# A change to a kernel

A Trainium2 kernel in Tile for eight cores. Each change is traced through the code before it is run; then its result is given, and at the end why.

## The inputs

From the reference program:

~~~python
kernel_name = 'mk_macaron_d1_jaxref_r8_c5fa5e'
_drawn_inputs = setup_float32
def setup_float32(seed: int=0):
    np.random.seed(seed)
    _w = jnp.asarray
    def _L0_attn_setup():
        import jax, jax.numpy as jnp
        import numpy as np
        import math
        T = 0.28
        EPS = 1e-06
        D_MODEL = 128
        N_HEADS = 16
        D_K = D_MODEL // N_HEADS
        def compute_radius(t, epsilon):
            raw = math.sqrt(4.0 * t * math.log(1.0 / epsilon))
            return max(int(math.ceil(raw * 2.0)), 1)
        RADIUS = compute_radius(T, EPS)
        WIN = RADIUS + 1
        key = jax.random.key(0)
        ks = jax.random.split(key, 5)
        B, S = (2, 512)
        x = jax.random.normal(ks[0], (B, S, D_MODEL), dtype=jnp.float32)
        scale = 1.0 / math.sqrt(D_MODEL)
        Wq = jax.random.normal(ks[1], (D_MODEL, D_MODEL), dtype=jnp.float32) * scale
        Wk = jax.random.normal(ks[2], (D_MODEL, D_MODEL), dtype=jnp.float32) * scale
        Wv = jax.random.normal(ks[3], (D_MODEL, D_MODEL), dtype=jnp.float32) * scale
        Wo = jax.random.normal(ks[4], (D_MODEL, D_MODEL), dtype=jnp.float32) * scale
        return {'x': x, 'Wq': Wq, 'Wk': Wk, 'Wv': Wv, 'Wo': Wo}
    _L0_attn_in = _L0_attn_setup()
    def _L0_ffn_setup():
        import jax, jax.numpy as jnp
        import numpy as np
        D = 128
        H = 512
        E = 8
        K = 2
        B, S = (4, 256)
        key = jax.random.key(0)
        ks = jax.random.split(key, 8)
        def lin(k, fan_in, shape):
            bound = 1.0 / np.sqrt(fan_in)
            return jax.random.uniform(k, shape, jnp.float32, -bound, bound)
        return {'x': jax.random.normal(ks[0], (B, S, D), jnp.float32), 'Wg': lin(ks[1], D, (D, E)), 'bg': lin(ks[2], D, (E,)), 'W1': lin(ks[3], D, (E, D, H)), 'b1': lin(ks[4], D, (E, H)), 'W2': lin(ks[5], H, (E, H, D)), 'b2': lin(ks[6], H, (E, D))}
    _L0_ffn_in = _L0_ffn_setup()
    _d = {'L0_attn_x': _L0_attn_in['x'], 'L0_attn_Wq': _L0_attn_in['Wq'], 'L0_attn_Wk': _L0_attn_in['Wk'], 'L0_attn_Wv': _L0_attn_in['Wv'], 'L0_attn_Wo': _L0_attn_in['Wo'], 'L0_ffn_Wg': _L0_ffn_in['Wg'], 'L0_ffn_bg': _L0_ffn_in['bg'], 'L0_ffn_W1': _L0_ffn_in['W1'], 'L0_ffn_b1': _L0_ffn_in['b1'], 'L0_ffn_W2': _L0_ffn_in['W2'], 'L0_ffn_b2': _L0_ffn_in['b2']}
    _x0 = _d['L0_attn_x']
    _d['L0_attn_x'] = jax.random.normal(jax.random.fold_in(jax.random.key(0), 1), (32, 256, 128), dtype=_x0.dtype)
    del _x0
    return _d
def setup_float32(seed=0):
    import zlib
    import numpy as np
    out = dict(_drawn_inputs(seed))
    spreads = {}
    factors = {'L0_ffn_bg': 4.247, 'L0_ffn_b1': 8.0, 'L0_ffn_b2': 6.171}
    for name, (base, spread) in spreads.items():
        noise = np.random.default_rng([zlib.crc32(name.encode()), seed]).standard_normal(out[name].shape)
        drawn = base * np.exp(spread * noise) if base else spread * noise
        out[name] = jnp.asarray(drawn.astype(out[name].dtype))
    for name, factor in factors.items():
        out[name] = (out[name] * factor).astype(out[name].dtype)
    return out
def setup_inputs():
    return {k: jnp.asarray(v).astype(jnp.bfloat16) for k, v in setup_float32(0).items()}
~~~

## The kernel

This version passes the check below.

~~~python
import numpy as np
import ml_dtypes
from contextlib import ExitStack
from concourse import mybir
import concourse.bass as bass
from concourse.ap import AP
F32 = mybir.dt.float32
BF = mybir.dt.bfloat16
AF = mybir.ActivationFunctionType
OP = mybir.AluOpType
AX = mybir.AxisListType
NE, H, D, W = 8, 512, 128, 9
G, T, P = 4, 2, 128
S = 256
EPS = 1e-5
INV2T = 1.0 / (2.0 * 0.28)
FIRST = (-1, -1, 0.5, 1, 2.5, 3)
REST = (3, 3.5, 4, 4.5, 6, 7.5, 9.5, 10, 10.5, 11)
ATTN = (2, 3, 4.5, 5, 5.5, 8, 11, 12, 12.5, 13, 13.5, 14, 14.5, 15, 15.5, 16.5, 17, 18, 19.5, 20, 20.5, 22, 23.5, 24)
HOLD = (1, 3)
def input_shard_spec():
    return {"L0_attn_x": (("core_a", "core_b", "hbm"), None, None)}
def _consts():
    bf = ml_dtypes.bfloat16
    d = np.arange(128)
    sel = np.zeros((128, 2, 32), np.float32)
    selt = np.zeros((128, 8, 128), np.float32)
    for c in range(8):
        sel[d, c % 2, 16 * (c % 2) + d // 8] = 1.0
        selt[16 * c + d // 8, c, d] = 1.0
    mask = np.zeros((128, W, 8), np.float32)
    for j in range(W):
        for t in range(8):
            if t + j < 8:
                mask[0:16, j, t] = -1e30
    rest = np.concatenate([sel.reshape(128, 64), mask.reshape(128, 72), selt.reshape(128, 1024)], 1)
    return np.eye(128, dtype=np.float32).astype(bf), rest.astype(bf)
def kernel(tc, ins, outs):
    nc = tc.nc
    id_np, rest_np = _consts()
    id_d, rest_d = nc.inline_tensor(id_np, name="c_id"), nc.inline_tensor(rest_np, name="c_rest")
    with ExitStack() as es:
        cst = es.enter_context(tc.sbuf_pool(name="cst", bufs=1))
        wk = es.enter_context(tc.sbuf_pool(name="wk", bufs=2))
        xtp = es.enter_context(tc.sbuf_pool(name="xtp", bufs=5))
        gk = es.enter_context(tc.sbuf_pool(name="gk", bufs=3))
        bk = es.enter_context(tc.sbuf_pool(name="bk", bufs=5))
        hp = es.enter_context(tc.sbuf_pool(name="hp", bufs=6))
        ph = es.enter_context(tc.psum_pool(name="ph", bufs=3))
        py = es.enter_context(tc.psum_pool(name="py", bufs=2))
        pf = es.enter_context(tc.psum_pool(name="pf", bufs=1))
        pa = es.enter_context(tc.psum_pool(name="pa", bufs=2))
        nc.scalar.preload_act_table(AF.Gelu)
        warm = cst.tile([P, 512], BF, name="warm")
        nc.vector.memset(warm[:], 0.0)
        mhalf = cst.tile([P, 3 * T], F32, name="mhalf")
        nc.vector.memset(mhalf[:], -0.5)
        x0 = cst.tile([P, T, D], BF, name="x0")
        x123 = cst.tile([P, G - 1, T, D], BF, name="x123")
        xs = [x0[:]] + [x123[:, g] for g in range(G - 1)]
        xv = ins["L0_attn_x"][:, :, :].flatten_outer_dims().rearrange("(g p t) d -> p g t d", g=G, p=P)
        w1r = cst.tile([P, NE, H], BF, name="w1r")
        w1b = cst.tile([P, NE, H], BF, name="w1b")
        w1f = cst.tile([P, NE, H], BF, name="w1f")
        w2 = cst.tile([P, NE, 4, D], BF, name="w2")
        ident = cst.tile([P, P], BF, name="ident")
        rest = cst.tile([P, 64 + 72 + 1024], BF, name="rest")
        sel = rest[:, 0:64].rearrange("p (c j) -> p c j", c=2)
        mask = rest[:, 64:136].rearrange("p (c j) -> p c j", c=W)
        selt = rest[:, 136:1160].rearrange("p (c j) -> p c j", c=8)
        wgr = cst.tile([P, NE], BF, name="wgr")
        wgb = cst.tile([P, NE], BF, name="wgb")
        wgh = cst.tile([P, NE], BF, name="wgh")
        wgl = cst.tile([P, NE], BF, name="wgl")
        b2f = cst.tile([P, 3, T, D], BF, name="b2f")
        wqkvo = [cst.tile([P, D], BF, name=n) for n in ("Wq", "Wk", "Wv", "Wo")]
        wq, wk_, wv, wo = wqkvo
        W1, W2 = ins["L0_ffn_W1"], ins["L0_ffn_W2"]
        nc.gpsimd.dma_start(out=w1f[127:128, :, :], in_=ins["L0_ffn_b1"][:, :].rearrange("(o e) h -> o e h", o=1))
        nc.vector.memset(wgl[:], 0.0)
        nc.gpsimd.dma_start(out=wgh[127:128, :], in_=ins["L0_ffn_bg"][:].rearrange("(o e) -> o e", o=1))
        nc.sync.dma_start(out=x0[:], in_=xv[:, 0])
        nc.scalar.dma_start(out=ident[:], in_=id_d[:, :])
        nc.scalar.dma_start(out=wgr[:], in_=ins["L0_ffn_Wg"][:, :])
        nc.scalar.dma_start(out=wgb[:], in_=ins["L0_ffn_Wg"][127, :].partition_broadcast(P))
        for i, (lo, n) in enumerate(((0, 1), (1, 1), (2, 2), (4, 2), (6, 2))):
            hi = lo + n
            nc.sync.dma_start(out=w1r[:, lo:hi], in_=W1[lo:hi, :, :].rearrange("e d h -> d e h"))
            nc.sync.dma_start(out=w1b[:, lo:hi], in_=W1[lo:hi, 127, :].partition_broadcast(P))
            nc.sync.dma_start(out=w2[:, lo:hi], in_=W2[lo:hi, :, :].rearrange("e (p c) d -> p e c d", c=4))
            if i == 2:
                nc.sync.dma_start(out=x123[:], in_=xv[:, 1:G])
        for n, w_ in zip(("Wq", "Wk", "Wv", "Wo"), wqkvo):
            nc.sync.dma_start(out=w_[:], in_=ins["L0_attn_" + n][:, :])
        nc.sync.dma_start(out=rest[:], in_=rest_d[:, :])
        def load_b2():
            nc.gpsimd.memset(b2f[:], 0.0)
            for i in range(3):
                for t in range(T):
                    r0 = 8 * (T * i + t)
                    nc.gpsimd.dma_start(out=b2f[r0:r0 + 8, i, t, :], in_=ins["L0_ffn_b2"][:, :])
        xnf = []
        kvpad = []
        gtp = []
        for g in range(G):
            xn = cst.tile([P, T, D], BF, name=f"xnf{g}")
            nc.vector.memset(xn[:, :, 127:128], 1.0)
            xnf.append(xn)
            k = cst.tile([P, 2, 264], BF, name=f"kp{g}")
            v = cst.tile([P, 264], BF, name=f"vp{g}")
            nc.vector.memset(k[:, 0, 0:8], 0.0)
            nc.vector.memset(v[:, 0:8], 0.0)
            kvpad.append((k, v))
        for i in range(2):
            gp = cst.tile([P, P], BF, name=f"gtp{i}")
            nc.vector.memset(gp[:], 0.0)
            gtp.append(gp)
        def win(tile_, off, *dims):
            a = tile_[:, off:off + 1]
            return AP(a.tensor, a.offset, [list(a.ap[0])] + [list(d_) for d_ in dims])
        wgd = cst.tile([P, NE], F32, name="wgd")
        def fold_wg():
            nc.vector.tensor_tensor(wgd[:], wgr[:], wgb[:], op=OP.subtract)
            nc.vector.tensor_copy(wgh[0:127, :], wgd[0:127, :])
            nc.vector.tensor_tensor(wgl[0:127, :], wgd[0:127, :], wgh[0:127, :], op=OP.subtract)
        folded = set()
        def fold_w1(e):
            if e not in folded:
                folded.add(e)
                nc.vector.tensor_tensor(w1f[0:127, e], w1r[0:127, e], w1b[0:127, e], op=OP.subtract)
        rs_i = []
        def layernorm(x, tag, xn, nd, pool, mid=None):
            st = wk.tile([P, T, 6], F32, name="st" + tag)
            mv = wk.tile([P, T, 2], F32, name="mv" + tag)
            for t in range(T):
                nc.vector.bn_stats(st[:, t, :], x[:, t, :])
            for t in range(T):
                nc.vector.bn_aggr(mv[:, t, :], st[:, t, :])
            ve = wk.tile([P, T], F32, name="ve" + tag)
            nc.vector.tensor_scalar(ve[:], mv[:, :, 1], EPS, None, op0=OP.add)
            rs = wk.tile([P, T], F32, name="rs" + tag)
            rs_i.append(nc.gpsimd.tensor_tensor(rs[:], ve[:], mhalf[:, 0:T], op=OP.pow).ins)
            if mid is not None:
                mid()
            yield
            for t in range(T):
                nc.vector.tensor_scalar(xn[:, t, 0:nd], x[:, t, 0:nd], mv[:, t, 0:1], rs[:, t:t + 1],
                                        op0=OP.subtract, op1=OP.mult)
            return pool.tile([P, T, P], BF, name="pt", tag="pf" if pool is pf else "pa")
        def ffn_norm(x, g, mid=None):
            pt = yield from layernorm(x, "f", xnf[g], D - 1, pf, mid)
            yield
            for t in range(T):
                nc.tensor.transpose(pt[:, t, :], xnf[g][:, t, :], ident[:])
            xnT = xtp.tile([P, T, P], BF, name="xnT")
            state["first"] = nc.vector.tensor_copy(xnT[:], pt[:]).ins
            return xnT
        gcount = [0]
        def ffn_gates(xl, xnTs, idx):
            n = len(xl)
            nt = n * T
            pl = pf.tile([P, nt, NE], F32, name="pl", tag="pf")
            for t in range(nt):
                for i in range(2):
                    nc.tensor.matmul(pl[:, t, :], lhsT=xnTs[t // T][:, t % T, :], rhs=(wgh, wgl)[i][:],
                                     start=(i == 0), stop=(i == 1))
            lg0 = gk.tile([P, nt, NE], F32, name="lg0")
            nc.vector.tensor_copy(lg0[:], pl[:])
            top = gk.tile([P, nt, 8], F32, name="top")
            for t in range(nt):
                nc.vector.max(top[:, t, :], lg0[:, t, :])
            lg = gk.tile([P, nt, NE], F32, name="lg")
            nc.vector.tensor_tensor(lg[:], lg0[:], top[:, :, 0:1].to_broadcast([P, nt, NE]), op=OP.subtract)
            th = gk.tile([P, nt, NE], F32, name="th")
            nc.scalar.activation(th[:], lg[:], AF.Tanh, scale=0.5)
            ge = gk.tile([P, nt, NE], F32, name="ge")
            nc.vector.tensor_tensor(ge[:], lg0[:], top[:, :, 1:2].to_broadcast([P, nt, NE]), op=OP.is_ge)
            yield
            den = gk.tile([P, nt, NE], F32, name="den")
            nc.vector.tensor_scalar(den[:], th[:], -1.0, 1.0, op0=OP.mult, op1=OP.add)
            nc.vector.reciprocal(den[:], den[:])
            ex = gk.tile([P, nt, NE], F32, name="ex")
            nc.vector.scalar_tensor_tensor(ex[:], th[:], 1.0, den[:], op0=OP.add, op1=OP.mult)
            sm = gk.tile([P, nt], F32, name="sm")
            nc.vector.tensor_reduce(sm[:], ex[:], axis=AX.X, op=OP.add)
            nc.vector.reciprocal(sm[:], sm[:])
            gt = gk.tile([P, nt, NE], F32, name="gt")
            nc.vector.tensor_tensor(ge[:], ge[:], ex[:], op=OP.mult)
            nc.vector.scalar_tensor_tensor(gt[:], ge[:], 0.5, sm[:].unsqueeze(2).to_broadcast([P, nt, NE]),
                                           op0=OP.mult, op1=OP.mult)
            for i in range(n):
                gates[idx[i]] = gt[:, T * i:T * i + T, :]
            gtb = gtp[gcount[0] % 2]
            gcount[0] += 1
            nc.gpsimd.tensor_copy(gtb[:, 0:nt * NE], gt[:].rearrange("p t e -> p (t e)"))
            yield
            pg = pf.tile([P, P], BF, name="pg", tag="pf")
            nc.tensor.transpose(pg[:], gtb[:], ident[:])
            gT = gk.tile([P, P], BF, name="gT")
            nc.vector.tensor_copy(gT[:], pg[:])
            yield
            for i in range(n):
                pb = pf.tile([P, T, D], F32, name="pb", tag="pf")
                nc.tensor.matmul(pb[:].rearrange("p t d -> p (t d)"), lhsT=gT[:],
                                 rhs=b2f[:, i].rearrange("p t d -> p (t d)"), start=True, stop=True)
                base = bk.tile([P, T, D], F32, name="base")
                nc.vector.tensor_tensor(base[:], pb[:], xl[i], op=OP.add)
                bases[idx[i]] = base
                accumulate(idx[i])
                if i < n - 1:
                    yield
        state, gates, bases, xT, hTs, accs, p2s, result = {}, {}, {}, {}, {}, {}, {}, {}
        JOBS = [(i, (0, 1)) for i in range(2 * G - 1)] + [(2 * G - 1, (0,)), (2 * G - 1, (1,))]
        W1OPS, W2OPS = [], []
        for jb, (_, ts) in enumerate(JOBS):
            for e in range(NE):
                W1OPS += [(jb, e, h) for h in range(len(ts))]
                W2OPS += [(jb, e, t) for t in ts]
        def w1_op(jb, e, h):
            k, ts = JOBS[jb]
            n = len(ts)
            if h == 0:
                hTs[jb, e] = hp.tile([P, 4, n * P], BF, name="hT")
            p1 = ph.tile([P, 4 // n, n * P], F32, name="p1")
            src = xT[k][:, ts[0]:ts[0] + n, :].rearrange("d t p -> d (t p)")
            c0 = 4 // n * h
            for c in range(4 // n):
                nc.tensor.matmul(p1[:, c, :], lhsT=w1f[:, e].rearrange("d (m c) -> d m c", c=4)[:, :, c0 + c],
                                 rhs=src, start=True, stop=True)
            nc.scalar.activation(hTs[jb, e][:, c0:c0 + 4 // n, :], p1[:], AF.Gelu)
        pend = {}
        def accumulate(k):
            if k in bases:
                for tmp in pend.pop(k, []):
                    for i in range(2):
                        nc.gpsimd.tensor_tensor(bases[k][:], bases[k][:], tmp[:, i], op=OP.add)
        def w2_op(jb, e, t):
            k, ts = JOBS[jb]
            single = len(ts) == 1
            if t == ts[0] and (single or e % 2 == 0):
                p2s[jb] = py.tile([P, 2, T, D], F32, name="p2")
            p2 = p2s[jb]
            for c in range(4):
                nc.tensor.matmul(p2[:, e % 2, t, :], lhsT=hTs[jb, e][:, c, (t - ts[0]) * P:(t - ts[0] + 1) * P],
                                 rhs=w2[:, e, c, :], start=(c == 0), stop=(c == 3))
            last = e == NE - 1 and t == ts[-1]
            if last:
                res = cst.tile([P, len(ts), D], F32 if k < G else BF, name=f"res{jb}")
                result[jb] = res[:]
            if single:
                base = bases[k]
                nc.vector.scalar_tensor_tensor(res[:, 0, :] if last else base[:, t, :], p2[:, e % 2, t, :],
                                               gates[k][:, t, e:e + 1], base[:, t, :], op0=OP.mult, op1=OP.add)
            if single or e % 2 == 0 or t == 0:
                return last
            gv = gates[k].rearrange("p t e -> p e t")[:, e - 1:e + 1, :].unsqueeze(3).to_broadcast([P, 2, T, D])
            tmp = hp.tile([P, 2, T, D], F32, name="tmp")
            nc.vector.tensor_tensor(tmp[:], p2[:], gv, op=OP.mult)
            if not last:
                pend.setdefault(k, []).append(tmp)
                accumulate(k)
                return False
            base = bases[k]
            eng = nc.vector if k < G else nc.gpsimd
            eng.tensor_tensor(base[:], base[:], tmp[:, 0], op=OP.add)
            eng.tensor_tensor(res[:], base[:], tmp[:, 1], op=OP.add)
            return True
        def attn(x, g):
            xn = wk.tile([P, T, D], BF, name="xna")
            pt = yield from layernorm(x, "a", xn, D, pa)
            yield
            for t in range(T):
                nc.tensor.transpose(pt[:, t, :], xn[:, t, :], ident[:])
            xnT = wk.tile([P, P, T], BF, name="xnTa")
            nc.scalar.activation(xnT[:].rearrange("d p t -> d t p"), pt[:], AF.Copy)
            xf = xnT[:].rearrange("d p t -> d (p t)")
            k, v = kvpad[g]
            yield
            pq = pa.tile([P, 2, S], F32, name="pq", tag="pa")
            for i, w_ in enumerate((wk_, wq)):
                nc.tensor.matmul(pq[:, i, :], lhsT=w_[:], rhs=xf, start=True, stop=True)
            nc.vector.tensor_copy(k[:, :, 8:264], pq[:])
            yield
            pv = pa.tile([P, S], F32, name="pv", tag="pa")
            nc.tensor.matmul(pv[:], lhsT=wv[:], rhs=xf, start=True, stop=True)
            nc.scalar.activation(v[:, 8:264], pv[:], AF.Copy)
            yield
            q = k[:, 1, 8:264]
            prod = wk.tile([P, W, S], BF, name="prod")
            for eng, j0, jn in ((nc.gpsimd, 7, 2), (nc.vector, 0, 4), (nc.vector, 4, 3)):
                eng.tensor_tensor(prod[:, j0:j0 + jn, :], q.unsqueeze(1).to_broadcast([P, jn, S]),
                                  win(k[:, 0], j0, (1, jn), (1, S)), op=OP.mult)
            yield
            ps = pa.tile([P, W, 32], F32, name="ps", tag="pa")
            for par in range(2):
                for cg in range(4):
                    c = 2 * cg + par
                    nc.tensor.matmul(ps[32 * cg:32 * cg + 32, :, :], lhsT=sel[:, par, :],
                                     rhs=prod[:, :, c * 32:(c + 1) * 32], start=(par == 0), stop=(par == 1 and cg > 0))
            nc.tensor.matmul(ps[0:32, :, 0:8], lhsT=ident[:, 0:32], rhs=mask, start=False, stop=True)
            mx = wk.tile([P, 32], F32, name="mx")
            nc.vector.tensor_reduce(mx[:], ps[:].rearrange("p w t -> p t w"), axis=AX.X, op=OP.max)
            s = wk.tile([P, W, 32], F32, name="s")
            nc.vector.tensor_tensor(s[:], ps[:], mx[:].unsqueeze(1).to_broadcast([P, W, 32]), op=OP.subtract)
            state["hold"] = (state["now"] + HOLD[0], state["now"] + HOLD[1])
            ex = wk.tile([P, W, 32], BF, name="exa")
            nc.scalar.activation(ex[:], s[:], AF.Exp, scale=INV2T)
            yield
            sm = wk.tile([P, 32], F32, name="sma")
            nc.vector.tensor_reduce(sm[:], ex[:].rearrange("p w t -> p t w"), axis=AX.X, op=OP.add)
            nc.vector.reciprocal(sm[:], sm[:])
            ew = wk.tile([P, W, 32], BF, name="ew")
            nc.vector.tensor_tensor(ew[:], ex[:], sm[:].unsqueeze(1).to_broadcast([P, W, 32]), op=OP.mult)
            ev = wk.tile([P, W, S], BF, name="ev")
            for c in range(8):
                yield
                pe = pa.tile([P, W, 32], F32, name="pe", tag="pa")
                nc.tensor.matmul(pe[:], lhsT=selt[:, c, :], rhs=ew[:], start=True, stop=True)
                o_ = ev[:, :, 32 * c:32 * c + 32]
                vv = win(v, 32 * c, (1, W), (1, 32))
                if c in (1, 4):
                    es_ = wk.tile([P, W, 32], BF, name="es")
                    nc.scalar.activation(es_[:], pe[:], AF.Copy)
                    nc.gpsimd.tensor_tensor(o_, es_[:], vv, op=OP.mult)
                else:
                    nc.vector.tensor_tensor(o_, pe[:], vv, op=OP.mult)
            yield
            po = pa.tile([P, T, D], F32, name="po", tag="pa")
            for t in range(T):
                for j in range(W):
                    nc.tensor.matmul(po[:, t, :], lhsT=ev[:, j, :].rearrange("d (i t) -> d i t", t=T)[:, :, t],
                                     rhs=wo[:], start=(j == 0), stop=(j == W - 1))
                if t == 0:
                    yield
            x2 = cst.tile([P, T, D], F32, name=f"x2_{g}")
            nc.vector.tensor_tensor(x2[:], po[:], x, op=OP.add)
            xT[G + g] = yield from ffn_norm(x2[:], g)
            yield
            yield from ffn_gates([x2[:]], [xT[G + g]], [G + g])
        def prep_first():
            xT[0] = yield from ffn_norm(xs[0], 0, lambda: fold_w1(0))
            yield
            fold_wg()
            yield from ffn_gates(xs[0:1], [xT[0]], [0])
        def prep_rest():
            n = G - 1
            st = wk.tile([P, n * T, 6], F32, name="st3")
            mv = wk.tile([P, n * T, 2], F32, name="mv3")
            for t in range(n * T):
                nc.vector.bn_stats(st[:, t, :], x123[:, t // T, t % T, :])
            for t in range(n * T):
                nc.vector.bn_aggr(mv[:, t, :], st[:, t, :])
            ve = wk.tile([P, n * T], F32, name="ve3")
            nc.vector.tensor_scalar(ve[:], mv[:, :, 1], EPS, None, op0=OP.add)
            rs = wk.tile([P, n * T], F32, name="rs3")
            nc.gpsimd.tensor_tensor(rs[:], ve[:], mhalf[:], op=OP.pow)
            yield
            for t in range(n * T):
                nc.vector.tensor_scalar(xnf[1 + t // T][:, t % T, 0:D - 1], x123[:, t // T, t % T, 0:D - 1],
                                        mv[:, t, 0:1], rs[:, t:t + 1], op0=OP.subtract, op1=OP.mult)
            for g in range(1, G):
                yield
                pt = pf.tile([P, T, P], BF, name="pt", tag="pf")
                for t in range(T):
                    nc.tensor.transpose(pt[:, t, :], xnf[g][:, t, :], ident[:])
                xT[g] = xtp.tile([P, T, P], BF, name="xnT")
                nc.vector.tensor_copy(xT[g][:], pt[:])
            yield
            yield from ffn_gates(xs[1:], [xT[g] for g in range(1, G)], [1, 2, 3])
        def output(jb):
            k, ts = JOBS[jb]
            n, g = len(ts), k - G
            every = cst.tile([P, 8, n * D], BF, name=f"every{jb}")
            with tc.collective(replica_groups=[list(range(8))], shared_outs=[every[:]], sems=1) as cc:
                (recv,) = cc.sems
                cc.remote_dma_broadcast_einops(every[:], result[jb].rearrange("p t d -> p (t d)"), remote_sem=recv,
                                               repeat="R p f -> S p R f")
                cc.wait_inc(recv, 16, acquire=[every[:]])
            for h in range(2):
                nc.sync.dma_start(out=ov[g, :, 4 * h:4 * h + 4, ts[0]:ts[0] + n],
                                  in_=every[:, 4 * h:4 * h + 4, :].rearrange("p r (t d) -> p r t d", t=n))
        ov = outs[0][:, :, :].flatten_outer_dims().rearrange("(r g p t) d -> g p r t d", r=8, g=G, p=P)
        todo = []
        def launch(gen, dues):
            next(gen)
            todo.extend((due, gen) for due in dues)
        def run_due(now):
            for item in sorted([i_ for i_ in todo if i_[0] <= now], key=lambda i_: i_[0]):
                todo.remove(item)
                next(item[1], None)
        PE, DVE = mybir.EngineType.PE, mybir.EngineType.DVE
        state["hold"] = (-1, -1)
        w1_done = 0
        def next_w1():
            nonlocal w1_done
            w1_op(*W1OPS[w1_done])
            w1_done += 1
        def steps(lo, hi):
            for j in range(lo, hi):
                now = state["now"] = j / 2
                if j == 1:
                    with tc.issue_after(rs_i[0]):
                        load_b2()
                if j == 3:
                    launch(prep_rest(), REST)
                if j % 2 == 0 and j // 2 + 2 < NE:
                    for e in range(j // 2 + 1, j // 2 + 3):
                        fold_w1(e)
                run_due(now)
                if not state["hold"][0] <= now < state["hold"][1]:
                    lead = 4 if j < 8 else 6
                    for _ in range(2 if j % 2 == 0 or j < 2 else 1):
                        if w1_done < min(j + lead, len(W1OPS)):
                            next_w1()
                while w1_done < min(j + 2, len(W1OPS)):
                    next_w1()
                jb, e, t = W2OPS[j]
                if w2_op(jb, e, t):
                    if JOBS[jb][0] < G:
                        launch(attn(result[jb], jb), [now + 0.5 + d_ for d_ in ATTN])
                    else:
                        output(jb)
        with tc.manual_schedule(engines={PE, DVE}):
            pw = ph.tile([P, 512], F32, name="p1")
            for _ in range(11):
                nc.tensor.matmul(pw[:], lhsT=warm[:, 0:P], rhs=warm[:], start=True, stop=True)
            launch(prep_first(), FIRST)
            run_due(-1)
            steps(0, 4)
        with tc.manual_schedule(engines={DVE}):
            with tc.issue_after(state["first"]):
                steps(4, len(W2OPS))
~~~

## The check

Each version is built for the chip and then run in the instruction-level simulator with its race detector on. The run must end, and the outputs must be finite and agree with the reference within bounds. A version can fail by a data race, a semaphore race, a deadlock, NaN or inf, wrong values, a read of memory that it has not written, or a refusal by the build. The simulator fills memory that was never written with NaN and refuses most reads of bytes that still belong to an earlier tile. Tile gives a tile its slot at its first write; tiles of one tag take their slots in the order in which the code first writes them, while other ready work may be reordered; a deadlock over slots is found when the kernel is built. The race detector takes semaphore waits and drains, with what follows from them, as order. Queue order serves between TensorE's matmuls and transposes, except in the row-tile case below; on another engine it does not order a compute instruction's write after an earlier compute instruction's read, whatever the distance. It also counts as data races, when nothing orders them, two engines on one PSUM bank and 32-partition quadrant, reads included; two matmuls from different row tiles of one tiling mode into one bank and quadrant; and two Pool instructions in which different Q7 cores both read or both write the same 16 partitions, the cores being counted from each operand's start partition. A wait on an engine's compute instruction covers its earlier compute instructions. Most reads of SBUF or PSUM bytes last written under another tensor's name are refused, padding included.

## Change 1, to the kernel above

~~~diff
--- before.py
+++ after.py
@@ -76,17 +76,17 @@
         wqkvo = [cst.tile([P, D], BF, name=n) for n in ("Wq", "Wk", "Wv", "Wo")]
         wq, wk_, wv, wo = wqkvo
         W1, W2 = ins["L0_ffn_W1"], ins["L0_ffn_W2"]
+        nc.gpsimd.dma_start(out=ident[:], in_=id_d[:, :])
         nc.gpsimd.dma_start(out=w1f[127:128, :, :], in_=ins["L0_ffn_b1"][:, :].rearrange("(o e) h -> o e h", o=1))
         nc.vector.memset(wgl[:], 0.0)
+        nc.gpsimd.dma_start(out=wgr[:], in_=ins["L0_ffn_Wg"][:, :])
+        nc.gpsimd.dma_start(out=wgb[:], in_=ins["L0_ffn_Wg"][127, :].partition_broadcast(P))
         nc.gpsimd.dma_start(out=wgh[127:128, :], in_=ins["L0_ffn_bg"][:].rearrange("(o e) -> o e", o=1))
         nc.sync.dma_start(out=x0[:], in_=xv[:, 0])
-        nc.scalar.dma_start(out=ident[:], in_=id_d[:, :])
-        nc.scalar.dma_start(out=wgr[:], in_=ins["L0_ffn_Wg"][:, :])
-        nc.scalar.dma_start(out=wgb[:], in_=ins["L0_ffn_Wg"][127, :].partition_broadcast(P))
         for i, (lo, n) in enumerate(((0, 1), (1, 1), (2, 2), (4, 2), (6, 2))):
             hi = lo + n
             nc.sync.dma_start(out=w1r[:, lo:hi], in_=W1[lo:hi, :, :].rearrange("e d h -> d e h"))
-            nc.sync.dma_start(out=w1b[:, lo:hi], in_=W1[lo:hi, 127, :].partition_broadcast(P))
+            nc.scalar.dma_start(out=w1b[:, lo:hi], in_=W1[lo:hi, 127, :].partition_broadcast(P))
             nc.sync.dma_start(out=w2[:, lo:hi], in_=W2[lo:hi, :, :].rearrange("e (p c) d -> p e c d", c=4))
             if i == 2:
                 nc.sync.dma_start(out=x123[:], in_=xv[:, 1:G])
@@ -339,8 +339,8 @@
             yield from ffn_gates([x2[:]], [xT[G + g]], [G + g])
         def prep_first():
             xT[0] = yield from ffn_norm(xs[0], 0, lambda: fold_w1(0))
-            yield
             fold_wg()
+            yield
             yield from ffn_gates(xs[0:1], [xT[0]], [0])
         def prep_rest():
             n = G - 1
@@ -403,9 +403,8 @@
                         load_b2()
                 if j == 3:
                     launch(prep_rest(), REST)
-                if j % 2 == 0 and j // 2 + 2 < NE:
-                    for e in range(j // 2 + 1, j // 2 + 3):
-                        fold_w1(e)
+                if j % 2 == 0 and j // 2 + 1 < NE:
+                    fold_w1(j // 2 + 1)
                 run_due(now)
                 if not state["hold"][0] <= now < state["hold"][1]:
                     lead = 4 if j < 8 else 6
~~~

### Trace

1. The diff, in order.
   - Hunk 1 moves the loads of `ident`, `wgr` and `wgb` from `nc.scalar` to `nc.gpsimd`, with `ident` ahead of the `w1f[127:128]` load.
   - Hunk 1 also moves the five `w1b` broadcast loads from `nc.sync` to `nc.scalar`. No shape, dtype or tile changes.
   - Hunk 2 moves `fold_wg()` ahead of a `yield` in `prep_first`. It touches `wgd`, `wgh` and `wgl`.
   - Hunk 3 changes how far ahead `fold_w1` runs. At even `j` it folds only `j // 2 + 1`, under `j // 2 + 1 < NE`, where it folded `j // 2 + 1` and `j // 2 + 2`. It touches `w1f[0:127, e]`.

2. Hunk 1, legality. The moved loads go from DRAM to SBUF, and neither dtype changes: the inline identity is bf16 and the inputs are bf16. The Trainium skill on DMA ties only transpose, accumulate and cast to one issuing path, and none of these loads does any of them. `partition_broadcast(P)` repeats a source, which that page allows; each destination names each element once. Nothing here is illegal.

3. Does some reader rely on the old queue for order? `ident` is read by `nc.tensor.transpose(pt[:, t, :], xnf[g][:, t, :], ident[:])`. `wgr` and `wgb` are read by `nc.vector.tensor_tensor(wgd[:], wgr[:], wgb[:], op=OP.subtract)`. `w1b` is read by the `fold_w1` subtract. Each is a read after a write that is traced earlier on the same tile, and the semaphores for such pairs are generated from tile accesses rather than from queues. The new queue changes arrival time only.

4. `wgh` has two writers. The DMA writes row 127, and `nc.vector.tensor_copy(wgh[0:127, :], wgd[0:127, :])` writes rows 0 to 126. For `wgl`, a memset of all rows comes first and the subtract overwrites rows 0 to 126. Both tiles are whole before `ffn_gates` reads them, and no line of hunk 1 alters that.

5. Hunk 2, run by hand. `launch(prep_first(), FIRST)` runs to the `yield` in `layernorm`, after `mid()` has called `fold_w1(0)`. The first due of -1 writes `xnf[0]` and stops at the `yield` of `ffn_norm`. The second due of -1 transposes, copies `xnT`, sets `state["first"]`, assigns `xT[0]`, and now also runs `fold_wg()` before yielding. At 0.5 `ffn_gates` starts, which reads `wgh` and `wgl`. The number of yields is unchanged, so the dues 0.5, 1, 2.5 and 3 still meet the same four segments of `ffn_gates`. The `fold_wg` writes still precede the `pl` matmuls. This hunk closes.

6. Hunk 3: is every `w1f[:, e]` folded before the W1 matmul that reads it? The reader is `lhsT=w1f[:, e].rearrange("d (m c) -> d m c", c=4)[:, :, c0 + c]`, over all 128 partitions. The writers are the DMA to `w1f[127:128, :, :]` (row 127 only) and `fold_w1(e)` for rows 0 to 126. No memset covers `w1f`.

7. For job 0, `ts = (0, 1)`, so `W1OPS[i]` has `e = i // 2` for i from 0 to 15. `state["hold"]` is (-1, -1) until an attention generator sets it, which is after job 0 ends, so no hold applies here. The lead is 4 while `j < 8`.
   - j=0: `fold_w1(1)`. Two tries with limit 4 issue ops 0 and 1 (e=0, folded in step 5). `w1_done` = 2.
   - j=1: no fold. `j < 2` gives two tries with limit 5, which issue ops 2 and 3 (e=1, folded). `w1_done` = 4.
   - j=2: `fold_w1(2)`. Two tries with limit 6 issue ops 4 and 5 (e=2, folded). `w1_done` = 6.
   - j=3: odd, so no fold. One try with limit `3 + 4` = 7; 6 < 7, so op 6 is issued, with e=3.

8. At j=3 the set `folded` is {0, 1, 2}. `fold_w1(3)` comes only at j=4, from `j // 2 + 1` = 3. Could another line write `w1f[0:127, 3]` earlier? The calls to `fold_w1` are the `mid` lambda with 0 and the one in `steps`; there is no third. So `w1_op(0, 3, 0)` reads 127 rows that nothing has written. In the old code j=2 folded 2 and 3, which covered this op.

9. Can the scheduler put the fold before the matmul? Dependencies follow trace order: the matmul is traced first, so the later fold of e=3 becomes a write after a read and has to wait for it. PE and DVE are also under `manual_schedule` here, and j=4 lies in the second block. The read before the write therefore holds on every schedule.

10. What do the bytes hold? `w1f` is in `cst` with bufs=1 under its own name, and row 127 gave the tile its slot. Rows 0 to 126 of expert 3 have never been written, so they hold the simulator's NaN fill. The matmul contracts over partitions, so `p1`, `hT` and then token block 0's `p2` would all carry NaN. The root event is the read of unwritten memory.

11. Later trips. j=4: `fold_w1(3)`, then ops 7 and 8 within limit 8: the try at 7 < 8 issues op 7 (e=3, h=1, folded by now) and 8 < 8 stops. j=5: limit 9, op 8 has e=4, while `fold_w1(4)` comes at j=6. The same fault recurs. j=8: lead 6, limit 14; `w1_done` is already 11 after j=7 (limit 11), and ops 11 and 12 reach e=6 while `fold_w1(5)` has only just run. The last fold, 7, comes at j=12. So e=4 and higher experts are also read early.

12. Weighing. Hunks 1 and 2 close on tracked tile dependencies and an unchanged yield count. Hunk 3 makes op 6 at j=3 read `w1f[0:127, 3]` one step before its only writer, on every schedule. The tracked write after that read means no race is expected. NaN downstream is a consequence of this read, which is met first. The forecast is a failure by a read of never-written memory.

Verdict before the run: it reads memory that it has not written, or goes out of bounds (chance of passing: 3 in 100).

### Result

The version read memory that it had not written, or went out of bounds.

~~~text
concourse.bass_interp.WorkerFailure: Worker process crashed during simulation: 1 (exit code 1), 2 (exit code 1), 3 (exit code 1), 4 (exit code 1), 5 (exit code 1), 6 (exit code 1), 7 (exit code 1), 8 (exit code 1)
Worker 1 raised RuntimeError: Attempt to read data for sbuf tensor w1f_133 (id: 12) accessed memory that's partially uninitialized
(The other workers' errors are in this exception's `raised`, and on stderr.)
~~~

## Trying a fix

Steps 8 and 10 found it: `w1f_133` is the message's name for `w1f`, and "partially uninitialized" fits row 127 loaded above 127 unfolded rows. Step 11 lists the later experts. Folding inside `w1_op` puts each expert's writer before its first matmul, whatever the lead.

~~~diff
--- before.py
+++ after.py
@@ -221,4 +221,5 @@
             n = len(ts)
             if h == 0:
+                fold_w1(e)
                 hTs[jb, e] = hp.tile([P, 4, n * P], BF, name="hT")
             p1 = ph.tile([P, 4 // n, n * P], F32, name="p1")
~~~

Every expert is first read at `h == 0` of job 0, so experts 3 to 7 are folded just before ops 6, 8, 10, 12 and 14; the set `folded` makes later calls empty. No tile is added. The folds enter the manual DVE order later than in the passing kernel, but need only loads traced at the start, so no waiting cycle is expected. A fault hidden in the moved loads is the small remaining risk. Chance of passing: 92 in 100.

The patched version passed the check.

The pass confirms that, in the simulator, every expert is folded before its first W1 matmul; the patched version was not run on a chip. It cures the fault and adds no more order than that read needs. It gives up the even-step pace for experts 3 to 7, whose calls in `steps` are now empty. By the code, folding `j // 2 + 2` too at even `j`, while it is below `NE`, would also serve (not run). Hunks 1 and 2 passed together with the fold in `w1_op`.

## Why change 1 failed

The deciding rule is that a read's wait for a write is built only from a writer traced earlier, so no wait that Tile builds can hold a read for a fold that is traced after it. The code gives the order of the fold and the matmul, and the message reports the unwritten read. Before the change, the loop's second fold, `j // 2 + 2`, kept pace with the W1 lead. A chip would be harmed too: by the code, the matmul would multiply 127 rows of leftover SBUF bytes (not run).

The trace in hindsight. Steps 7 and 8 decided it, and they hold. The recount agrees with the limits there and in step 11. The result settles that the build accepted the kernel and that the read was refused before any NaN reached an output. The early reads of experts 4 to 7 (step 11) come after op 6 in code order, and the message does not show them; the patched version lacks them, since `w1_op` now folds its expert at `h == 0`, ahead of the matmuls.

To carry over. When a change delays a producer that is called from a software-pipelined loop, tabulate per iteration which index the consumer's lead has reached against which index has been produced, the odd iterations included.
